# A change to a kernel

A Trainium2 kernel in Tile. Each change is traced through the code before it is run; then its result is given, and at the end why.

## The inputs

From the reference program:

~~~python
kernel_name = 'mk_seq_preln_d2_jaxref_r4_1acac3'
~~~

The reference program's inputs, by name, type and shape:

~~~text
L0_attn_x: float32 [4, 2048, 256]
L0_attn_ln1_w: float32 [256]
L0_attn_mu_r: float32 [256]
L0_attn_mu_k: float32 [256]
L0_attn_mu_v: float32 [256]
L0_attn_mu_w: float32 [256]
L0_attn_mu_g: float32 [256]
L0_attn_Wr: float32 [256, 256]
L0_attn_Wk: float32 [256, 256]
L0_attn_Wv: float32 [256, 256]
L0_attn_Wg: float32 [256, 256]
L0_attn_Wo: float32 [256, 256]
L0_attn_w0: float32 [256]
L0_attn_wA: float32 [256, 64]
L0_attn_wB: float32 [64, 256]
L0_attn_u: float32 [16, 16]
L0_attn_gn_w: float32 [16, 16]
L0_attn_gn_b: float32 [16, 16]
L0_attn_ln2_w: float32 [256]
L0_attn_ffn_w1: float32 [256, 1024]
L0_attn_ffn_w2: float32 [1024, 256]
L0_ffn_shared_up: float32 [2, 128, 256]
L0_ffn_shared_down: float32 [2, 256, 128]
L0_ffn_routed_up: float32 [16, 128, 256]
L0_ffn_routed_down: float32 [16, 256, 128]
L0_ffn_router_w: float32 [16, 256]
L1_attn_W_in: float32 [1024, 256]
L1_attn_W_conv: float32 [512, 1, 4]
L1_attn_b_conv: float32 [512]
L1_attn_W_x: float32 [32, 512]
L1_attn_W_dt: float32 [512, 512]
L1_attn_b_dt: float32 [512]
L1_attn_W_out: float32 [256, 512]
L1_attn_A_log: float32 [512, 16]
L1_attn_D: float32 [512]
L1_ffn_router_w0: float32 [256, 32]
L1_ffn_wg0: float32 [32, 256, 128]
L1_ffn_wu0: float32 [32, 256, 128]
L1_ffn_wd0: float32 [32, 128, 256]
L1_ffn_router_w1: float32 [256, 32]
L1_ffn_wg1: float32 [32, 256, 128]
L1_ffn_wu1: float32 [32, 256, 128]
L1_ffn_wd1: float32 [32, 128, 256]
~~~

## The kernel

This version passes the check below. Parts that the changes do not touch are left out, as marked.

~~~python
from contextlib import nullcontext
import numpy as np
import concourse.bacc as bacc
import concourse.bass as bass
import concourse.tile as tile
from concourse import mybir
from concourse._compat import with_exitstack
from concourse.bass_utils import run_bass_kernel_spmd
F32 = mybir.dt.float32
I32 = mybir.dt.int32
AF = mybir.ActivationFunctionType
ALU = mybir.AluOpType
AX = mybir.AxisListType
PSUM = bass.MemoryType.PSUM
DRAM = bass.MemoryType.DRAM
P = 128
D = 256
KC = D // P
TC = 512
S = TC // P
HD = 16
NFF = 1024
E0, K0, SH0 = 16, 4, 2
DI, NS, NCONV = 512, 16, 4
G = DI // P
E1, K1 = 32, 2
EPS_LN = 1e-5
EPS_RMS = 1e-6
C_ID, C_BLK, C_CEN, C_AVG, C_TRI, C_ONE = (i * P for i in range(6))
# ... lines 30 to 33 left out
QB = 32
NC = P // QB
# ... lines 36 to 38 left out
M_CONV, M_BC, M_BD, M_D, M_A = 0, 16, 20, 24, 28
# ... lines 40 to 45 left out
class Common:
    def __init__(self, tc, pool, consts):
# ... lines 48 to 50 left out
        self.eps = pool.tile([P, 3], F32, name="eps_sb")
        for i, v in enumerate((EPS_LN, EPS_RMS, 1.0)):
            self.nc.vector.memset(self.eps[:, i : i + 1], v)
        self.ident = self.c[:, C_ID : C_ID + P]
    def mat(self, col):
        return self.c[:, col : col + P]
    def stats(self, pool, xt):
        nc = self.nc
        st = pool.tile([P, S, 6], F32, name="bn_st")
        mv = pool.tile([P, S, 2], F32, name="bn_mv")
        for s in range(S):
            nc.vector.bn_stats(st[:, s, :], xt[:, s, :])
            nc.vector.bn_aggr(mv[:, s, :], st[:, s, :])
        return mv
    def rsqrt(self, pool, v, which, name):
        r = pool.tile([P, S], F32, name=name)
        self.nc.scalar.activation(r, v, AF.Sqrt, bias=self.eps[:, which : which + 1])
        self.nc.vector.reciprocal(r, r)
        return r
# ... lines 70 to 75 left out
    def to_features(self, psum, tok, put):
        for kc in range(KC):
            pt = psum.tile([P, TC], F32, tag="mm", name="pt")
            for s in range(S):
                self.nc.tensor.transpose(
                    pt[:, s * P : (s + 1) * P], tok[:, s, kc * P : (kc + 1) * P], self.ident
                )
            put(kc, pt)
@with_exitstack
def rwkv_phase(ctx, tc, cm, nb, nt, x_in, x_out, w):
    nc = tc.nc
    wp = ctx.enter_context(tc.tile_pool(name="a_w", bufs=1))
    p1 = ctx.enter_context(tc.tile_pool(name="a_1", bufs=1))
    p2 = ctx.enter_context(tc.tile_pool(name="a_2", bufs=2))
    sm = ctx.enter_context(tc.tile_pool(name="a_s", bufs=3))
    psum = ctx.enter_context(tc.tile_pool(name="a_ps", bufs=4, space=PSUM))
    pacc = ctx.enter_context(tc.tile_pool(name="a_acc", bufs=2, space=PSUM))
    dram = ctx.enter_context(tc.tile_pool(name="a_dr", bufs=3, space=DRAM))
# ... lines 94 to 112 left out
    state = wp.tile([P, nb, KC, HD], F32, name="a_state")
    nc.vector.memset(state, 0.0)
    def col(v, kc):
        return vec[:, v + kc : v + kc + 1]
    def project(name, xm, put):
        for mc in range(KC):
            pp = psum.tile([P, TC], F32, tag="mm", name=f"p_{name}")
            for kc in range(KC):
                nc.tensor.matmul(
                    pp, sq[name][:, kc, mc * P : (mc + 1) * P], xm[:, kc, :],
                    start=(kc == 0), stop=(kc == KC - 1),
                )
            put(mc, pp)
    def front(b, t):
        xt = p2.tile([P, S, D], F32, name="a_x")
        nc.sync.dma_start(xt, x_in(b, t).rearrange("(s p) d -> p s d", p=P))
        mv = cm.stats(sm, xt)
        rs = cm.rsqrt(sm, mv[:, :, 1], 0, "a_rs")
# ... lines 131 to 134 left out
        xn = p2.tile([P, S, D], F32, name="a_xn")
# ... lines 136 to 166 left out
        pl = psum.tile([P, TC], F32, tag="mm", name="p_lora")
        for kc in range(KC):
# ... lines 169 to 174 left out
            pw = psum.tile([P, TC], F32, tag="mm", name="p_w")
            nc.tensor.matmul(pw, wb[:, mc * P : (mc + 1) * P], tw, start=True, stop=True)
            nc.scalar.activation(d[:, mc, :], pw, AF.Exp, bias=col(V_W0, mc))
        nc.scalar.activation(d, d, AF.Exp, scale=-1.0)
        return xt, xn, r, k, v, d, g, vd
    JB, JS = 8, 4
    def back(b, t, xt, xn, r, k, v, d, g, vd):
        acc = pacc.tile([P, KC, TC], F32, tag="acc", name="a_acc")
        for half in range(KC):
# ... lines 184 to 215 left out
        for half in range(KC):
# ... lines 217 to 220 left out
            pb = psum.tile([P, TC], F32, tag="mm", name="p_bonus")
            nc.tensor.matmul(pb, cm.mat(C_BLK), ruk, start=True, stop=True)
            nc.vector.tensor_tensor(ruk, pb, v[:, half, :], ALU.mult)
            oh = o[:, half, :]
            nc.vector.tensor_tensor(oh, acc[:, half, :], ruk, ALU.add)
            pc = psum.tile([P, TC], F32, tag="mm", name="p_cen")
            nc.tensor.matmul(pc, cm.mat(C_CEN), oh, start=True, stop=True)
            s2 = p2.tile([P, TC], F32, name="a_s2")
            nc.scalar.activation(s2, pc, AF.Square)
            pv = psum.tile([P, TC], F32, tag="mm", name="p_var")
            nc.tensor.matmul(pv, cm.mat(C_AVG), s2, start=True, stop=True)
            nc.scalar.activation(s2, pv, AF.Sqrt, bias=cm.eps[:, 0:1])
            nc.vector.reciprocal(s2, s2)
            nc.vector.tensor_tensor(oh, pc, s2, ALU.mult)
            nc.vector.tensor_scalar(oh, oh, col(V_GNW, half), col(V_GNB, half), ALU.mult, ALU.add)
            nc.vector.tensor_tensor(oh, oh, g[:, half, :], ALU.mult)
        po = pacc.tile([P, S, D], F32, tag="acc", name="a_po")
        for s in range(S):
            for kc in range(KC):
                nc.tensor.matmul(
                    po[:, s, :], o[:, kc, s * P : (s + 1) * P], sq["Wo"][:, kc, :],
                    start=(kc == 0), stop=(kc == KC - 1),
                )
        x1 = p1.tile([P, S, D], F32, name="a_x1")
        nc.vector.tensor_tensor(x1, po, xn, ALU.add)
        mv = cm.stats(sm, x1)
        ms = sm.tile([P, S], F32, name="a_ms")
        nc.vector.tensor_tensor(ms, mv[:, :, 0], mv[:, :, 0], ALU.mult)
        nc.vector.tensor_tensor(ms, ms, mv[:, :, 1], ALU.add)
        rs = cm.rsqrt(sm, ms, 1, "a_rs")
        h2n = p1.tile([P, S, D], F32, name="a_h2n")
        for s in range(S):
            nc.vector.tensor_scalar_mul(h2n[:, s, :], x1[:, s, :], rs[:, s : s + 1])
        h2 = p1.tile([P, KC, TC], F32, name="a_h2")
        cm.to_features(
            psum, h2n,
            lambda kc, pt: nc.scalar.activation(h2[:, kc, :], pt, AF.Copy, scale=col(V_LN2, kc)),
        )
        nc.gpsimd.tensor_tensor(x1, x1, xt, ALU.add)
        a = p1.tile([P, NFF // P, TC], F32, name="a_act")
        for fc in range(NFF // P):
            pf = psum.tile([P, TC], F32, tag="mm", name="p_f1")
            for kc in range(KC):
                nc.tensor.matmul(
                    pf, w1[:, kc, fc * P : (fc + 1) * P], h2[:, kc, :],
                    start=(kc == 0), stop=(kc == KC - 1),
                )
            nc.scalar.activation(a[:, fc, :], pf, AF.Gelu)
        pf = pacc.tile([P, S, D], F32, tag="acc", name="a_pf")
# ... lines 270 to 275 left out
        nc.vector.tensor_tensor(x1, pf, x1, ALU.add)
        nc.sync.dma_start(x_out(b, t).rearrange("(s p) d -> p s d", p=P), x1)
    pipeline(nb, nt, front, back)
def pipeline(nb, nt, front, back):
    ahead = None
    for t in range(nt):
        for b in range(nb):
            got = front(b, t)
            if ahead is not None:
                back(*ahead)
            ahead = (b, t, *got)
    back(*ahead)
@with_exitstack
def moe_phase(ctx, tc, cm, nb, nt, x_in, x_out, w, beside=None):
    nc = tc.nc
    ne = SH0 + E0
    wp = ctx.enter_context(tc.tile_pool(name="b_w", bufs=1))
    p2 = ctx.enter_context(tc.tile_pool(name="b_2", bufs=2))
    p3 = ctx.enter_context(tc.tile_pool(name="b_3", bufs=3))
    sm = ctx.enter_context(tc.tile_pool(name="b_s", bufs=3))
    psum = ctx.enter_context(tc.tile_pool(name="b_ps", bufs=4, space=PSUM))
    pacc = ctx.enter_context(tc.tile_pool(name="b_acc", bufs=2, space=PSUM))
    dram = ctx.enter_context(tc.tile_pool(name="b_dr", bufs=3, space=DRAM))
    router = wp.tile([P, KC, E0], F32, name="b_router")
    nc.scalar.dma_start(router, w["router"].rearrange("(c p) e -> p c e", p=P))
    up = wp.tile([P, ne, KC, P], F32, name="b_up")
    nc.scalar.dma_start(up, w["up"].rearrange("e (c p) m -> p e c m", p=P))
    down = wp.tile([P, ne, D], F32, name="b_down")
    nc.scalar.dma_start(down, w["down"].rearrange("e p d -> p e d"))
    def front(b, t):
        if beside is not None:
            beside(b, t)
        xt = p2.tile([P, S, D], F32, name="b_x")
        nc.sync.dma_start(xt, x_in(b, t).rearrange("(s p) d -> p s d", p=P))
        mv = cm.stats(sm, xt)
        rs = cm.rsqrt(sm, mv[:, :, 1], 0, "b_rs")
        xn = p2.tile([P, S, D], F32, name="b_xn")
        cm.normalize(xn, xt, mv, rs)
        y = p2.tile([P, KC, TC], F32, name="b_y")
        cm.to_features(psum, xn, lambda kc, pt: nc.scalar.copy(y[:, kc, :], pt))
        pl = psum.tile([P, S, E0], F32, tag="mm", name="p_logit")
        for s in range(S):
            for kc in range(KC):
                nc.tensor.matmul(
                    pl[:, s, :], y[:, kc, s * P : (s + 1) * P], router[:, kc, :],
                    start=(kc == 0), stop=(kc == KC - 1),
                )
        prob = softmax(nc, sm, pl, S, E0, "b_prob")
        left = sm.tile([P, S, E0], F32, name="b_left")
        nc.vector.tensor_copy(left, prob)
        for _ in range(K0):
            _, hot = first_max(cm, sm, left, S, E0, "b_hot")
            nc.vector.scalar_tensor_tensor(left, hot, -4.0, left, ALU.mult, ALU.add)
        gate = sm.tile([P, S, E0], F32, name="b_gate")
        nc.vector.scalar_tensor_tensor(gate, left, -1.0, prob, ALU.is_lt, ALU.mult)
        pg = psum.tile([E0, TC], F32, tag="mm", name="p_gate")
        for s in range(S):
            nc.tensor.transpose(pg[:, s * P : (s + 1) * P], gate[:, s, :], cm.ident)
        gt = sm.tile([E0, TC], F32, name="b_gt")
        nc.scalar.copy(gt, pg)
        gd = dram.tile([E0, TC], F32, name="b_gd")
        nc.sync.dma_start(gd, gt)
        return xt, y, gd
    GB = 4
    def back(b, t, xt, y, gd):
        acc = pacc.tile([P, S, D], F32, tag="acc", name="b_acc")
        def down_proj(e, act):
            for s in range(S):
                nc.tensor.matmul(
                    acc[:, s, :], act[:, s * P : (s + 1) * P], down[:, e, :],
                    start=(e == 0 and s % 2 == 0), stop=(e == ne - 1), skip_group_check=True,
                )
        ahead = None
        for e in range(ne):
            r = e - SH0
            if r >= 0 and r % GB == 0:
                gb = p2.tile([P, GB, TC], F32, name="b_gb")
                nc.sync.dma_start(
                    gb.rearrange("p e t -> p (e t)"), bcast_dram(gd[r : r + GB, :], P)
                )
            pu = psum.tile([P, TC], F32, tag="mm", name="p_up")
            for kc in range(KC):
                nc.tensor.matmul(
                    pu, up[:, e, kc, :], y[:, kc, :], start=(kc == 0), stop=(kc == KC - 1)
                )
            act = p3.tile([P, TC], F32, name="b_act")
            nc.scalar.activation(act, pu, AF.Gelu)
            if r >= 0:
                nc.vector.tensor_tensor(act, act, gb[:, r % GB, :], ALU.mult)
            if ahead is not None:
                down_proj(*ahead)
            ahead = (e, act)
        down_proj(*ahead)
        xo = p2.tile([P, S, D], F32, name="b_xo")
        nc.vector.tensor_tensor(xo, acc, xt, ALU.add)
        nc.sync.dma_start(x_out(b, t).rearrange("(s p) d -> p s d", p=P), xo)
    pipeline(nb, nt, front, back)
def softmax(nc, pool, logits, n, ne, name):
    mx = pool.tile([P, n], F32, name=f"{name}_mx")
    nc.vector.tensor_reduce(mx, logits, AX.X, ALU.max)
    p = pool.tile([P, n, ne], F32, tag=name, name=name)
    nc.vector.tensor_tensor(p, logits, mx.unsqueeze(2).to_broadcast([P, n, ne]), ALU.subtract)
    nc.scalar.activation(p, p, AF.Exp)
    nc.vector.tensor_reduce(mx, p, AX.X, ALU.add)
    nc.vector.reciprocal(mx, mx)
    nc.vector.tensor_tensor(p, p, mx.unsqueeze(2).to_broadcast([P, n, ne]), ALU.mult)
    return p
def first_max(cm, pool, v, n, ne, name):
    nc = cm.nc
    hot = pool.tile([P, n, ne], F32, name=name)
    m = pool.tile([P, n], F32, name=f"{name}_m")
    i = pool.tile([P, n], F32, name=f"{name}_i")
    iota = cm.c[:, C_IOTA : C_IOTA + ne].unsqueeze(1).to_broadcast([P, n, ne])
    nc.vector.tensor_reduce(m, v, AX.X, ALU.max)
    nc.vector.tensor_tensor(hot, v, m.unsqueeze(2).to_broadcast([P, n, ne]), ALU.is_equal)
    nc.vector.scalar_tensor_tensor(hot, hot, -64.0, iota, ALU.mult, ALU.add)
    nc.vector.tensor_reduce(i, hot, AX.X, ALU.min)
    nc.vector.tensor_tensor(hot, hot, i.unsqueeze(2).to_broadcast([P, n, ne]), ALU.is_equal)
    return m, hot
@with_exitstack
def mamba_phase(ctx, tc, cm, nb, nt, x_in, x_out, xn_out, logits, w):
    nc = tc.nc
    wp = ctx.enter_context(tc.tile_pool(name="c_w", bufs=1))
# ... lines 399 to 404 stand in the diff
    pacc = ctx.enter_context(tc.tile_pool(name="c_acc", bufs=1, space=PSUM))
    dram = ctx.enter_context(tc.tile_pool(name="c_dr", bufs=3, space=DRAM))
    NM = NS // NC
    vec = wp.tile([P, M_END], F32, name="c_vec")
    nc.scalar.dma_start(vec, w["mvec"])
    red = wp.tile([P, QB], F32, name="c_red")
    nc.scalar.dma_start(red, w["consts"][:, C_RED:C_END])
    win = wp.tile([P, KC, 2 * DI], F32, name="c_win")
    nc.scalar.dma_start(win, w["W_in"].rearrange("(c p) n -> p c n", p=P))
    wx = wp.tile([P, G, NS], F32, name="c_wx")
    nc.scalar.dma_start(wx, w["W_x"].rearrange("(c p) n -> p c n", p=P))
    wdt = wp.tile([P, G, DI], F32, name="c_wdt")
    nc.scalar.dma_start(wdt, w["W_dt"].rearrange("(c p) n -> p c n", p=P))
    wout = wp.tile([P, G, D], F32, name="c_wout")
    nc.scalar.dma_start(wout, w["W_out"].rearrange("(c p) n -> p c n", p=P))
    router = wp.tile([P, KC, 2 * E1], F32, name="c_router")
    nc.scalar.dma_start(router, w["router1"].rearrange("(c p) n -> p c n", p=P))
    am = wp.tile([P, G * NS], F32, name="c_A")
    nc.scalar.activation(am, vec[:, M_A : M_A + G * NS], AF.Exp)
    nc.vector.tensor_scalar_mul(am, am, -1.0)
    one = wp.tile([P, 2], F32, name="c_one")
    nc.vector.memset(one[:, 0:1], 1.0)
    nc.vector.memset(one[:, 1:2], -1.0)
    ones = cm.mat(C_ONE)[0:1, 0:1].to_broadcast([1, TC])
    bdt = wp.tile([1, DI], F32, name="c_bdt")
    nc.scalar.dma_start(bdt, w["b_dt"])
    dd_w = wp.tile([P, G, P], F32, name="c_Dw")
    for g in range(G):
        nc.vector.tensor_scalar_mul(dd_w[:, g, :], cm.ident, vec[:, M_D + g : M_D + g + 1])
    past = wp.tile([P, nb, G, NCONV - 1], F32, name="c_past")
    nc.vector.memset(past, 0.0)
    state = wp.tile([P, nb, G, NM, NC], F32, name="c_state")
# ... lines 437 to 585 stand in the diff
def grouped_phase(ctx, tc, cm, nt, x_in, xn_in, logits, xs, x_out, w):
    nc = tc.nc
    nblk = blocks(nt)
    keep = ctx.enter_context(tc.tile_pool(name="d_k", bufs=1))
    wnp = ctx.enter_context(tc.tile_pool(name="d_wn", bufs=nt // S))
    dram = ctx.enter_context(tc.tile_pool(name="d_dr", bufs=1, space=DRAM))
    wn = []
    for q in range(nt // S):
        wn.append(wnp.tile([P, S, D], F32, name="d_wn"))
        nc.scalar.dma_start(wn[q], xn_in(q).rearrange("(s p) d -> p s d", p=P))
    pos = [keep.tile([P, 2 * nt], I32, name=f"d_pos{k}") for k in range(K1)]
    wgt = [keep.tile([P, 2 * nt], F32, name=f"d_wgt{k}") for k in range(K1)]
    owner = keep.tile([1, 2, nblk], I32, name="d_owner")
    route(tc, cm, nt, nblk, logits, pos, wgt, owner)
    for g in range(2):
        for i in range(nt):
            for k in range(K1):
                put = nc.gpsimd.indirect_dma_start(
                    out=xs[g][:],
                    out_offset=bass.IndirectOffsetOnAxis(
                        ap=pos[k][:, g * nt + i : g * nt + i + 1], axis=0
                    ),
                    in_=wn[i // S][:, i % S, :],
                    in_offset=None,
                )
                if i + k > 0:
                    tc.declare_no_dep(put.ins, group=f"put{g}", reason="rows are distinct")
                tc.add_to_no_dep_group(f"put{g}", put.ins)
    accp = ctx.enter_context(tc.tile_pool(name="d_a", bufs=1))
    acc = accp.tile([P, nt, D], F32, name="d_acc")
    for q in range(nt // S):
        nc.scalar.dma_start(
            acc[:, q * S : (q + 1) * S, :], x_in(q).rearrange("(s p) d -> p s d", p=P)
        )
    p2 = ctx.enter_context(tc.tile_pool(name="d_2", bufs=2))
    p3 = ctx.enter_context(tc.tile_pool(name="d_3", bufs=3))
    wp = ctx.enter_context(tc.tile_pool(name="d_w", bufs=2 * S))
    yp = ctx.enter_context(tc.tile_pool(name="d_y", bufs=8))
    psum = ctx.enter_context(tc.tile_pool(name="d_ps", bufs=4, space=PSUM))
    pacc = ctx.enter_context(tc.tile_pool(name="d_acc", bufs=2, space=PSUM))
    ys = [dram.tile([nblk * P, D], F32, name=f"d_ys{g}") for g in range(2)]
    loads = []
    def hidden(g, q):
        xb = p3.tile([P, S, D], F32, name="d_xb")
        nc.sync.dma_start(
            xb, xs[g][q * S * P : (q + 1) * S * P, :].rearrange("(s p) d -> p s d", p=P)
        )
        ws = []
        for j in range(S):
            i = q * S + j
            ws.append(wp.tile([P, 6 * P], F32, name="d_wb"))
            with tc.issue_after(loads[-1].ins) if loads else nullcontext():
                e = nc.sync.value_load(owner[0:1, g, i : i + 1], min_val=0, max_val=E1 - 1)
            loads.append(
                nc.sync.dma_start(
                    ws[j], w[f"experts{g}"][bass.ds(e, 1), :, :].rearrange("o p n -> p (o n)")
                )
            )
        xt = p2.tile([P, KC, TC], F32, name="d_xt")
        cm.to_features(psum, xb, lambda kc, pt: nc.vector.tensor_copy(xt[:, kc, :], pt))
        pg, pu = (psum.tile([P, TC], F32, tag="mm", name=f"p_{n}") for n in ("gate", "up"))
        for j in range(S):
            cols = slice(j * P, (j + 1) * P)
            for m, pp in enumerate((pg, pu)):
                for kc in range(KC):
                    c = (m * KC + kc) * P
                    nc.tensor.matmul(
                        pp[:, cols], ws[j][:, c : c + P], xt[:, kc, cols],
                        start=(kc == 0), stop=(kc == KC - 1),
                    )
        h = p2.tile([P, TC], F32, name="d_h")
        nc.scalar.activation(h, pg, AF.Silu)
        nc.vector.tensor_tensor(h, h, pu, ALU.mult)
        return h, ws
    def finish(g, q, h, ws):
        po = pacc.tile([P, S, D], F32, name="p_down")
        for j in range(S):
            nc.tensor.matmul(
                po[:, j, :], h[:, j * P : (j + 1) * P], ws[j][:, 4 * P : 6 * P],
                start=True, stop=True,
            )
        yb = p2.tile([P, S, D], F32, name="d_yb")
        nc.scalar.copy(yb, po)
# ... lines 669 to 671 left out
    def combine(g, i):
        for k in range(K1):
            c = g * nt + i
            y = yp.tile([P, D], F32, name="d_y")
            nc.gpsimd.indirect_dma_start(
# ... lines 677 to 679 left out
                in_offset=bass.IndirectOffsetOnAxis(ap=pos[k][:, c : c + 1], axis=0),
            )
            nc.vector.scalar_tensor_tensor(
                acc[:, i, :], y, wgt[k][:, c : c + 1], acc[:, i, :], ALU.mult, ALU.add
# ... lines 684 to 697 left out
    for i in range(nt):
        combine(1, i)
        if i % S == S - 1:
            q = i // S
            nc.sync.dma_start(
                x_out(q).rearrange("(s p) d -> p s d", p=P), acc[:, q * S : (q + 1) * S, :]
            )
@with_exitstack
def route(ctx, tc, cm, nt, nblk, logits, pos, wgt, owner):
    nc = tc.nc
    n = 2 * nt
    pool = ctx.enter_context(tc.tile_pool(name="r_1", bufs=1))
    psum = ctx.enter_context(tc.tile_pool(name="r_ps", bufs=4, space=PSUM))
    lg = pool.tile([P, 2, nt, E1], F32, tag="r_a", name="r_lg")
    for g in range(2):
        nc.sync.dma_start(lg[:, g, :, :], logits[:, :, g * E1 : (g + 1) * E1])
    prob = softmax(nc, pool, lg.rearrange("p g i e -> p (g i) e"), n, E1, "r_prob")
    hots = []
    for k in range(K1):
        top, hot = first_max(cm, pool, prob, n, E1, f"r_hot{k}")
        hots.append(hot)
        nc.vector.tensor_scalar_mul(wgt[k], top, 0.5)
        if k + 1 < K1:
            nc.vector.scalar_tensor_tensor(prob, hot, -4.0, prob, ALU.mult, ALU.add)
    both = pool.tile([P, n, E1], F32, tag="r_b", name="r_both")
    nc.vector.tensor_tensor(both, hots[0], hots[1], ALU.add)
    row = pool.tile([P, n, E1], F32, tag="r_a", name="r_row")
    tot = pool.tile([P, 2 * E1, nt], F32, tag="r_prob", name="r_tot")
    m = min(TC // E1, nt)
    for c in range(0, n, m):
        pr = psum.tile([P, m, E1], F32, name="p_rank")
        src = both[:, c : c + m, :].rearrange("p i e -> p (i e)")
        nc.tensor.matmul(
            pr.rearrange("p i e -> p (i e)"), cm.mat(C_TRI), src, start=True, stop=True
        )
        nc.scalar.copy(row[:, c : c + m, :], pr)
        pt = psum.tile([P, m, E1], F32, name="p_tot")
        nc.tensor.matmul(
            pt.rearrange("p i e -> p (i e)"), cm.mat(C_ONE), src, start=True, stop=True
        )
        g, i = c // nt, c % nt
        nc.scalar.copy(
            tot[:, g * E1 : (g + 1) * E1, i : i + m].rearrange("p e i -> p i e"), pt
        )
    go = pool.tile([P, 2 * E1, nt], F32, name="r_go")
    nc.vector.memset(go, 1.0)
    nc.vector.memset(go[:, :, 0:1], 0.0)
    upto = pool.tile([P, 2 * E1, nt], F32, name="r_upto")
    nc.vector.tensor_tensor_scan(
        upto.rearrange("p e i -> p (e i)"), go.rearrange("p e i -> p (e i)"),
        tot.rearrange("p e i -> p (e i)"), 0.0, ALU.mult, ALU.add,
# ... lines 749 to 751 left out
    nc.vector.tensor_tensor(
        go, upto[:, :, nt - 1 : nt].to_broadcast([P, 2 * E1, nt]),
        first.unsqueeze(1).to_broadcast([P, 2 * E1, nt]), ALU.is_gt,
    )
    nb = pool.tile([P, 2 * E1], F32, name="r_nb")
    nc.vector.tensor_reduce(nb, go, AX.X, ALU.add)
    ends = pool.tile([P, 2 * E1], F32, name="r_ends")
    for g in range(2):
        e = slice(g * E1, (g + 1) * E1)
        nc.vector.tensor_tensor_scan(
            ends[:, e], cm.mat(C_ONE)[:, :E1], nb[:, e], 0.0, ALU.mult, ALU.add
# ... lines 763 to 770 left out
    for g in range(2):
        rows = row[:, g * nt : (g + 1) * nt, :]
# ... lines 773 to 790 left out
def layers(tc, nb, nt, w, out):
# ... lines 792 to 795 left out
    rows = blocks(tiles) * P
    with (
        tc.tile_pool(name="const", bufs=1) as pool,
        tc.tile_pool(name="between", bufs=1, space=DRAM) as dram,
    ):
        cm = Common(tc, pool, w["consts"])
# ... lines 802 to 806 left out
        x1, x2, x3, xn = (chunks(name) for name in ("x1", "x2", "x3", "xn"))
        logits = dram.tile([P, tiles, 2 * E1], F32, name="logits_dr")
        xs = [dram.tile([rows, D], F32, name=f"xs{g}_dr") for g in range(2)]
# ... lines 810 to 879 left out
def kernel(**inputs):
# ... lines 881 to 884 left out
    args = {
# ... lines 886 to 895 left out
~~~

## The check

Each version is built for the chip and then run in the instruction-level simulator with its race detector on. The run must end, and the outputs must be finite and agree with the reference within bounds. A version can fail by a data race, a semaphore race, a deadlock, NaN or inf, wrong values, a read of memory that it has not written, or a refusal by the build. The simulator fills memory that was never written with NaN and refuses most reads of bytes that still belong to an earlier tile. Tile gives a tile its slot at its first write; tiles of one tag take their slots in the order in which the code first writes them, while other ready work may be reordered; a deadlock over slots is found when the kernel is built.

## Change 1, to the kernel above

~~~diff
--- before.py
+++ after.py
@@ -399,6 +399,7 @@
     p1 = ctx.enter_context(tc.tile_pool(name="c_1", bufs=1))
     p2 = ctx.enter_context(tc.tile_pool(name="c_2", bufs=2))
     p3 = ctx.enter_context(tc.tile_pool(name="c_3", bufs=3))
+    p4 = ctx.enter_context(tc.tile_pool(name="c_4", bufs=4))
     sm = ctx.enter_context(tc.tile_pool(name="c_s", bufs=3))
     psum = ctx.enter_context(tc.tile_pool(name="c_ps", bufs=3, space=PSUM))
     pda = ctx.enter_context(tc.tile_pool(name="c_pda", bufs=4, space=PSUM))
@@ -437,149 +438,321 @@
     nc.vector.memset(state, 0.0)
     def col(v, i):
         return vec[:, v + i : v + i + 1]
-    def normalized(xt, name):
-        mv = cm.stats(sm, xt)
-        rs = cm.rsqrt(sm, mv[:, :, 1], 0, "c_rs")
-        sh = sm.tile([P, S], F32, name="c_sh")
+    def rows(ap):
+        return ap.rearrange("(s p) d -> p s d", p=P)
+    def moments(mv, name):
+        rs = sm.tile([P, S], F32, name=f"{name}_rs")
+        nc.scalar.activation(rs, mv[:, :, 1], AF.Ln, bias=cm.eps[:, 0:1])
+        nc.scalar.activation(rs, rs, AF.Exp, scale=-0.5)
+        return rs
+    def shift(mv, rs, name):
+        sh = sm.tile([P, S], F32, name=f"{name}_sh")
         nc.vector.scalar_tensor_tensor(sh, mv[:, :, 0], -1.0, rs, ALU.mult, ALU.mult)
-        out = p1.tile([P, S, D], F32, tag="c_n", name=name)
-        for s in range(S):
-            nc.scalar.activation(
-                out[:, s, :], xt[:, s, :], AF.Identity, bias=sh[:, s : s + 1],
-                scale=rs[:, s : s + 1],
-            )
+        return sh
+    def normal(out, x, s, rs, sh):
+        nc.scalar.activation(
+            out[:, s, :], x[:, s, :], AF.Identity, bias=sh[:, s : s + 1], scale=rs[:, s : s + 1]
+        )
+    def transposes(x, kc):
+        pt = psum.tile([P, TC], F32, tag="mm", name="pt")
+        for s in range(S):
+            nc.tensor.transpose(
+                pt[:, s * P : (s + 1) * P], x[:, s, kc * P : (kc + 1) * P], cm.ident
+            )
+        return pt
+    def copies(name, src, n, over):
+        out = p2.tile([P, n, TC], F32, name=name)
+        ap = bass.AP(
+            src.tensor, src.offset, [[over[0] * TC, NC], [over[1] * TC, QB], [1, n * TC]]
+        )
+        nc.sync.dma_start(out.rearrange("p n t -> p (n t)"), ap)
         return out
-    def front(b, t):
-        xt = p2.tile([P, S, D], F32, name="c_x")
-        nc.sync.dma_start(xt, x_in(b, t).rearrange("(s p) d -> p s d", p=P))
-        xn = normalized(xt, "c_xn")
-        z = p1.tile([P, KC, TC], F32, name="c_z")
-        cm.to_features(psum, xn, lambda kc, pt: nc.scalar.copy(z[:, kc, :], pt))
-        def project(n):
+    STEPS = G * NS
+    AHEAD = STEPS + 16
+    H = NCONV - 1
+    plan = {}
+    def at(step, fn, *args):
+        plan.setdefault(step, []).append((fn, args))
+    def front(n, c):
+        b, t = n % nb, n // nb
+        f = n * STEPS - AHEAD
+        def load():
+            c["x"] = p3.tile([P, S, D], F32, name="c_x")
+            nc.sync.dma_start(c["x"], rows(x_in(b, t)))
+            c["st"] = sm.tile([P, S, 6], F32, name="bn_st")
+            c["mv"] = sm.tile([P, S, 2], F32, name="bn_mv")
+        def stats(s):
+            nc.vector.bn_stats(c["st"][:, s, :], c["x"][:, s, :])
+            nc.vector.bn_aggr(c["mv"][:, s, :], c["st"][:, s, :])
+        def scale():
+            c["rs"] = moments(c["mv"], "c")
+        def move():
+            c["sh"] = shift(c["mv"], c["rs"], "c")
+            c["xn"] = p1.tile([P, S, D], F32, tag="c_n", name="c_xn")
+        def turn(kc):
+            c["pt"] = transposes(c["xn"], kc)
+        def turned(kc):
+            if kc == 0:
+                c["z"] = p1.tile([P, KC, TC], F32, tag="c_z", name="c_z")
+            nc.scalar.copy(c["z"][:, kc, :], c["pt"])
+        def project(i):
             pp = psum.tile([P, TC], F32, tag="mm", name="p_in")
             for kc in range(KC):
                 nc.tensor.matmul(
-                    pp, win[:, kc, n * P : (n + 1) * P], z[:, kc, :],
+                    pp, win[:, kc, i * P : (i + 1) * P], c["z"][:, kc, :],
                     start=(kc == 0), stop=(kc == KC - 1),
                 )
-            return pp
-        H = NCONV - 1
-        xs = p2.tile([P, G, TC], F32, name="c_xs")
-        for g in range(G):
+            c["pp"] = pp
+        def taken(g):
             xc = p2.tile([P, TC + H], F32, name="c_xc")
             nc.scalar.copy(xc[:, 0:H], past[:, b, g, :])
-            pp = project(g)
-            nc.scalar.copy(xc[:, H : TC + H], pp)
+            nc.scalar.copy(xc[:, H : TC + H], c["pp"])
+            cv = psum.tile([P, TC], F32, tag="mm", name="p_cv")
+            nc.scalar.activation(cv, c["pp"], AF.Copy, scale=col(M_CONV, g * NCONV + H))
             nc.scalar.copy(past[:, b, g, :], xc[:, TC : TC + H])
-            cv = psum.tile([P, TC], F32, tag="mm", name="p_cv")
-            nc.scalar.activation(cv, pp, AF.Copy, scale=col(M_CONV, g * NCONV + H))
+            c["xc"], c["cv"] = xc, cv
+        def conv(g, i):
+            if g == i == 0:
+                c["xs"] = p2.tile([P, G, TC], F32, name="c_xs")
+            out = c["xs"][:, g, :] if i == H - 1 else c["cv"]
+            nc.vector.scalar_tensor_tensor(
+                out, c["xc"][:, i : TC + i], col(M_CONV, g * NCONV + i), c["cv"],
+                ALU.mult, ALU.add,
+            )
+        def silu_x():
+            for g in range(G):
+                nc.scalar.activation(
+                    c["xs"][:, g, :], c["xs"][:, g, :], AF.Silu, bias=col(M_BC, g)
+                )
+            nc.scalar.preload_act_table_set("natural_log_exp_and_others")
+        def taken_res(g):
+            if g == 0:
+                c["res"] = p2.tile([P, G, TC], F32, name="c_res")
+            nc.scalar.copy(c["res"][:, g, :], c["pp"])
+        def silu_res():
+            for g in range(G):
+                nc.scalar.activation(c["res"][:, g, :], c["res"][:, g, :], AF.Silu)
+            nc.scalar.preload_act_table_set("natural_log_exp_and_others")
+        def b_of():
+            pb = psum.tile([NS, TC], F32, tag="mm", name="p_B")
+            for g in range(G):
+                nc.tensor.matmul(
+                    pb, wx[:, g, :], c["xs"][:, g, :], start=(g == 0), stop=(g == G - 1)
+                )
+            c["pb"] = pb
+        def b_out():
+            bt = p1.tile([NS, TC], F32, name="c_bt")
+            nc.scalar.copy(bt, c["pb"])
+            c["bd"] = dram.tile([NS, TC], F32, name="c_bd")
+            nc.scalar.dma_start(c["bd"], bt)
+        def b_in():
+            c["bb"] = copies("c_bb", c["bd"][:, :], NM, (NM, 0))
+        def dt_of(g, half):
+            if half == 0:
+                c["pd", g] = psum.tile([P, TC], F32, tag="mm", name="p_dt")
+            for k in range(2 * half, 2 * half + 2):
+                nc.tensor.matmul(
+                    c["pd", g], wdt[:, k, g * P : (g + 1) * P], c["xs"][:, k, :],
+                    start=(k == 0), stop=False,
+                )
+            if half == 1:
+                nc.tensor.matmul(
+                    c["pd", g], bdt[:, g * P : (g + 1) * P], ones, start=False, stop=True
+                )
+        def soft(g, i):
+            if i == 0:
+                c["e", g] = p2.tile([P, TC], F32, name="c_e")
+                nc.scalar.activation(c["e", g], c["pd", g], AF.Abs)
+            elif i == 1:
+                nc.scalar.activation(c["e", g], c["e", g], AF.Exp, scale=-1.0)
+            elif i == 2:
+                c["up"] = p1.tile([P, TC], F32, name="c_up")
+                nc.scalar.activation(c["up"], c["e", g], AF.Identity, bias=one[:, 0:1])
+            elif i == 3:
+                c["ln"] = p1.tile([P, TC], F32, name="c_ln")
+                nc.scalar.activation(c["ln"], c["up"], AF.Ln)
+            else:
+                nc.scalar.activation(c["up"], c["up"], AF.Identity, bias=one[:, 1:2])
+        def logs(g):
+            nc.gpsimd.tensor_tensor(c["e", g], c["e", g], c["up"], ALU.subtract)
+            nc.gpsimd.tensor_tensor(c["e", g], c["e", g], c["ln"], ALU.add)
+        def dt(g):
+            c["dt", g] = p2.tile([P, TC], F32, name="c_dt")
+            nc.vector.scalar_tensor_tensor(
+                c["dt", g], c["pd", g], 0.0, c["e", g], ALU.max, ALU.add
+            )
+        def dx(g):
+            c["dx", g] = p2.tile([P, TC], F32, name="c_dx")
+            nc.gpsimd.tensor_tensor(c["dx", g], c["dt", g], c["xs"][:, g, :], ALU.mult)
+        def put(g, k):
+            if g == k == 0:
+                c["sd"] = dram.tile([G, 2, QB, NC, TC], F32, name="c_sd")
+            nc.scalar.dma_start(
+                c["sd"][g, k].rearrange("i q t -> q i t"), c[("dt", "dx")[k], g]
+            )
+        at(f - 12, load)
+        for s in range(S):
+            at(f + s, stats, s)
+        at(f + 5, scale)
+        at(f + 6, move)
+        for s in range(S):
+            at(f + 8 + s // 2, lambda s=s: normal(c["xn"], c["x"], s, c["rs"], c["sh"]))
+        for kc in range(KC):
+            at(f + 11 + 3 * kc, turn, kc)
+            at(f + 13 + 3 * kc, turned, kc)
+        for g in range(G):
+            k = f + 18 + 3 * g
+            at(k, project, g)
+            at(k + 2, taken, g)
             for i in range(H):
-                nc.vector.scalar_tensor_tensor(
-                    cv, xc[:, i : TC + i], col(M_CONV, g * NCONV + i), cv, ALU.mult, ALU.add
-                )
-            nc.scalar.activation(xs[:, g, :], cv, AF.Silu, bias=col(M_BC, g))
-        res = p2.tile([P, G, TC], F32, name="c_res")
+                at(k + 3 + i, conv, g, i)
+        at(f + 34, silu_x)
         for g in range(G):
-            nc.scalar.activation(res[:, g, :], project(G + g), AF.Silu)
-        pb = psum.tile([NS, TC], F32, tag="mm", name="p_B")
+            at(f + 30 + 3 * g, project, G + g)
+            at(f + 32 + 3 * g, taken_res, g)
+        at(f + 46, silu_res)
+        at(f + 42, b_of)
+        at(f + 46, b_out)
+        at(f + 54, b_in)
         for g in range(G):
-            nc.tensor.matmul(pb, wx[:, g, :], xs[:, g, :], start=(g == 0), stop=(g == G - 1))
-        bt = p1.tile([NS, TC], F32, name="c_bt")
-        nc.scalar.copy(bt, pb)
-        bd = dram.tile([NS, TC], F32, name="c_bd")
-        nc.scalar.dma_start(bd, bt)
-        sd = dram.tile([G, 2, QB, NC, TC], F32, name="c_sd")
-        for g in range(G):
-            pd = psum.tile([P, TC], F32, tag="mm", name="p_dt")
-            for c in range(G):
-                nc.tensor.matmul(
-                    pd, wdt[:, c, g * P : (g + 1) * P], xs[:, c, :],
-                    start=(c == 0), stop=False,
-                )
+            k = f + 44 + 6 * g
+            at(k, dt_of, g, 0)
+            at(k + 2, dt_of, g, 1)
+            for i in range(5):
+                at(k + 6 + i, soft, g, i)
+            at(k + 11, logs, g)
+            at(k + 14, dt, g)
+            at(k + 15, dx, g)
+            at(k + 16, put, g, 0)
+            at(k + 19, put, g, 1)
+    def back(n, c):
+        b, t = n % nb, n // nb
+        f = n * STEPS
+        def steps_in(g):
+            c["dtr", g] = copies("c_dtr", c["sd"][g, 0], NC, (0, NC))
+        def inputs_in(g):
+            c["dxr", g] = copies("c_dxr", c["sd"][g, 1], NC, (0, NC))
+        def enter(g, m):
+            c["u", g, m] = p4.tile([P, NC, TC], F32, name="c_u")
+            nc.gpsimd.tensor_tensor(
+                c["u", g, m], c["dxr", g],
+                c["bb"][:, m : m + 1, :].to_broadcast([P, NC, TC]), ALU.mult,
+            )
+        def decay(i):
+            g, q = i // NS, i % NC
+            c["da", i] = pda.tile([P, TC], F32, name="c_da")
+            nc.scalar.activation(
+                c["da", i], c["dtr", g][:, q, :], AF.Exp, scale=am[:, i : i + 1]
+            )
+        def scan(i):
+            g, m, q = i // NS, i % NS // NC, i % NC
+            u = c["u", g, m][:, q, :]
+            nc.vector.tensor_tensor_scan(
+                u, c["da", i], u, state[:, b, g, m, q : q + 1], ALU.mult, ALU.add
+            )
+        def keep(g, m):
+            nc.scalar.copy(state[:, b, g, m, :], c["u", g, m][:, :, TC - 1])
+        def begin(g):
+            c["acc"] = pacc.tile([P, TC], F32, name="p_y")
             nc.tensor.matmul(
-                pd, bdt[:, g * P : (g + 1) * P], ones, start=False, stop=True
-            )
-            dt = p2.tile([P, TC], F32, name="c_dt")
-            e = p2.tile([P, TC], F32, name="c_e")
-            nc.scalar.activation(e, pd, AF.Abs)
-            nc.scalar.activation(e, e, AF.Exp, scale=-1.0)
-            up = p1.tile([P, TC], F32, name="c_up")
-            nc.scalar.activation(up, e, AF.Identity, bias=one[:, 0:1])
-            ln = p1.tile([P, TC], F32, name="c_ln")
-            nc.scalar.activation(ln, up, AF.Ln)
-            nc.scalar.activation(up, up, AF.Identity, bias=one[:, 1:2])
-            nc.gpsimd.tensor_tensor(e, e, up, ALU.subtract)
-            nc.gpsimd.tensor_tensor(e, e, ln, ALU.add)
-            nc.vector.scalar_tensor_tensor(dt, pd, 0.0, e, ALU.max, ALU.add)
-            dx = p2.tile([P, TC], F32, name="c_dx")
-            nc.gpsimd.tensor_tensor(dx, dt, xs[:, g, :], ALU.mult)
-            nc.scalar.dma_start(sd[g, 0].rearrange("i q t -> q i t"), dt)
-            nc.scalar.dma_start(sd[g, 1].rearrange("i q t -> q i t"), dx)
-        return xt, xs, res, bd, sd
-    def copies(pool, name, src, n, over):
-        out = pool.tile([P, n, TC], F32, name=name)
-        ap = bass.AP(
-            src.tensor, src.offset, [[over[0] * TC, NC], [over[1] * TC, QB], [1, n * TC]]
-        )
-        nc.sync.dma_start(out.rearrange("p n t -> p (n t)"), ap)
-        return out
-    def back(b, t, xt, xs, res, bd, sd):
-        bb = copies(p2, "c_bb", bd[:, :], NM, (NM, 0))
-        y = p1.tile([P, G, TC], F32, name="c_y")
-        for g in range(G):
-            dtr = copies(p3, "c_dtr", sd[g, 0], NC, (0, NC))
-            dxr = copies(p3, "c_dxr", sd[g, 1], NC, (0, NC))
-            acc = pacc.tile([P, TC], F32, name="p_y")
-            nc.tensor.matmul(
-                acc, dd_w[:, g, :], xs[:, g, :], start=True, stop=False, skip_group_check=True
-            )
-            for m in range(NM):
-                u = p3.tile([P, NC, TC], F32, name="c_u")
-                nc.gpsimd.tensor_tensor(
-                    u, dxr, bb[:, m : m + 1, :].to_broadcast([P, NC, TC]), ALU.mult
-                )
-                for q in range(NC):
-                    i = (g * NM + m) * NC + q
-                    da = pda.tile([P, TC], F32, name="c_da")
-                    nc.scalar.activation(da, dtr[:, q, :], AF.Exp, scale=am[:, i : i + 1])
-                    nc.vector.tensor_tensor_scan(
-                        u[:, q, :], da, u[:, q, :], state[:, b, g, m, q : q + 1],
-                        ALU.mult, ALU.add,
-                    )
-                nc.scalar.copy(state[:, b, g, m, :], u[:, :, TC - 1])
-                for q in range(NC):
+                c["acc"], dd_w[:, g, :], c["xs"][:, g, :], start=True, stop=False,
+                skip_group_check=True,
+            )
+        def add(g, m):
+            for q in range(NC):
+                nc.tensor.matmul(
+                    c["acc"][q * QB : (q + 1) * QB, :], red, c["u", g, m][:, q, :],
+                    start=False, stop=(m == NM - 1), skip_group_check=True,
+                )
+        def gated(g):
+            if g == 0:
+                c["y"] = p1.tile([P, G, TC], F32, name="c_y")
+            nc.vector.tensor_tensor(c["y"][:, g, :], c["acc"], c["res"][:, g, :], ALU.mult)
+        def out_of(h):
+            if h == 0:
+                c["xo"] = p1.tile([P, S, D], F32, name="c_xo")
+            c["po", h] = psum.tile([P, 2, D], F32, tag="mm", name="p_out")
+            for s in range(2):
+                for g in range(G):
+                    k = (2 * h + s) * P
                     nc.tensor.matmul(
-                        acc[q * QB : (q + 1) * QB, :], red, u[:, q, :],
-                        start=False, stop=(m == NM - 1), skip_group_check=True,
-                    )
-            nc.vector.tensor_tensor(y[:, g, :], acc, res[:, g, :], ALU.mult)
-        xo = p1.tile([P, S, D], F32, name="c_xo")
-        for h in range(0, S, 2):
-            po = psum.tile([P, 2, D], F32, tag="mm", name="p_out")
-            for s in range(h, h + 2):
-                for g in range(G):
-                    nc.tensor.matmul(
-                        po[:, s - h, :], y[:, g, s * P : (s + 1) * P], wout[:, g, :],
+                        c["po", h][:, s, :], c["y"][:, g, k : k + P], wout[:, g, :],
                         start=(g == 0), stop=(g == G - 1),
                     )
-            nc.vector.tensor_tensor(xo[:, h : h + 2, :], po, xt[:, h : h + 2, :], ALU.add)
-        nc.sync.dma_start(x_out(b, t).rearrange("(s p) d -> p s d", p=P), xo)
-        wn = normalized(xo, "c_wn")
-        nc.scalar.dma_start(xn_out(b, t).rearrange("(s p) d -> p s d", p=P), wn)
-        wt = p1.tile([P, KC, TC], F32, tag="c_z", name="c_wt")
-        cm.to_features(psum, wn, lambda kc, pt: nc.scalar.copy(wt[:, kc, :], pt))
-        pl = psum.tile([P, S, 2 * E1], F32, tag="mm", name="p_logit")
-        for s in range(S):
-            for kc in range(KC):
-                nc.tensor.matmul(
-                    pl[:, s, :], wt[:, kc, s * P : (s + 1) * P], router[:, kc, :],
-                    start=(kc == 0), stop=(kc == KC - 1),
-                )
-        lg = sm.tile([P, S, 2 * E1], F32, name="c_lg")
-        nc.scalar.copy(lg, pl)
-        i = (b * nt + t) * S
-        nc.scalar.dma_start(logits[:, i : i + S, :], lg)
-    pipeline(nb, nt, front, back)
+        def summed(h):
+            r = slice(2 * h, 2 * h + 2)
+            nc.vector.tensor_tensor(c["xo"][:, r, :], c["po", h], c["x"][:, r, :], ALU.add)
+        def store():
+            nc.sync.dma_start(rows(x_out(b, t)), c["xo"])
+            c["st"] = sm.tile([P, S, 6], F32, name="bn_st")
+            c["mv"] = sm.tile([P, S, 2], F32, name="bn_mv")
+        def stats(s):
+            nc.vector.bn_stats(c["st"][:, s, :], c["xo"][:, s, :])
+            nc.vector.bn_aggr(c["mv"][:, s, :], c["st"][:, s, :])
+        def scale():
+            c["rs"] = moments(c["mv"], "c")
+        def move():
+            c["sh"] = shift(c["mv"], c["rs"], "c")
+            c["wn"] = p1.tile([P, S, D], F32, tag="c_n", name="c_wn")
+        def store_wn():
+            nc.scalar.dma_start(rows(xn_out(b, t)), c["wn"])
+        def turn(kc):
+            c["pt"] = transposes(c["wn"], kc)
+        def turned(kc):
+            if kc == 0:
+                c["wt"] = p1.tile([P, KC, TC], F32, tag="c_z", name="c_wt")
+            nc.scalar.copy(c["wt"][:, kc, :], c["pt"])
+        def logit():
+            c["pl"] = psum.tile([P, S, 2 * E1], F32, tag="mm", name="p_logit")
+            for s in range(S):
+                for kc in range(KC):
+                    nc.tensor.matmul(
+                        c["pl"][:, s, :], c["wt"][:, kc, s * P : (s + 1) * P], router[:, kc, :],
+                        start=(kc == 0), stop=(kc == KC - 1),
+                    )
+        def logit_out():
+            lg = sm.tile([P, S, 2 * E1], F32, name="c_lg")
+            nc.scalar.copy(lg, c["pl"])
+            i = (b * nt + t) * S
+            nc.scalar.dma_start(logits[:, i : i + S, :], lg)
+        for g in range(G):
+            k = f + NS * g
+            at(k - 14, inputs_in, g)
+            at(k - 13, steps_in, g)
+            at(k + 4, begin, g)
+            for m in range(NM):
+                at(k + NC * m - 8, enter, g, m)
+                at(k + NC * m + 5, keep, g, m)
+                at(k + NC * m + 5, add, g, m)
+            at(k + NS + 3, gated, g)
+        for i in range(STEPS):
+            at(f + i - 3, decay, i)
+            at(f + i, scan, i)
+        e = f + STEPS
+        for h in range(2):
+            at(e + 4 + 4 * h, out_of, h)
+            at(e + 8 + 4 * h, summed, h)
+        at(e + 13, store)
+        for s in range(S):
+            at(e + 13 + s, stats, s)
+        at(e + 18, scale)
+        at(e + 20, move)
+        for s in range(S):
+            at(e + 21 + s // 2, lambda s=s: normal(c["wn"], c["xo"], s, c["rs"], c["sh"]))
+        at(e + 23, store_wn)
+        for kc in range(KC):
+            at(e + 24 + 3 * kc, turn, kc)
+            at(e + 26 + 3 * kc, turned, kc)
+        at(e + 30, logit)
+        at(e + 34, logit_out)
+    for n in range(nb * nt):
+        c = {}
+        front(n, c)
+        back(n, c)
+    with tc.manual_schedule():
+        for step in sorted(plan):
+            for fn, args in plan[step]:
+                fn(*args)
 def blocks(nt):
     return K1 * nt + E1
 @with_exitstack
~~~

### Trace

1. The diff, in order.
   - Hunk 1 adds pool `p4` ("c_4", bufs=4).
   - Hunk 2 removes `normalized`. It adds `moments` (`Ln`, then `Exp` with scale -0.5), `shift`, `normal` and `transposes`, and `copies` now always draws from `p2`.
   - The old `front` and `back` become closures filed under steps in `plan`, sharing one dict `c` per chunk.
   - `c_x` moves p2 to p3, `c_u` p3 to p4, `c_dtr` and `c_dxr` p3 to p2.
   - `silu_x` and `silu_res` batch the Silus and call `preload_act_table_set`.
   - `pipeline` is replaced by `with tc.manual_schedule()`, which walks `sorted(plan)`.

2. Numbers. NC = 128/32 = 4, NM = 4, G = 4, so STEPS = 64 and AHEAD = 80. For chunk n, front has f = 64n-80 and back has f = 64n, e = 64n+64. Within one step the order is that of the `at` calls: chunk by chunk, front before back. Each chunk gets a fresh `c` as an argument, so no closure sees another chunk's dict.

3. Space. `c_u`, `c_dtr` and `c_dxr` are 4·512·4 = 8 KiB a slot; `c_x` is 4 KiB. The change is +8 -8 -8 +4 = -4 KiB per partition. PSUM keeps 3 + 4 + 1 = 8 banks. Space closes.

4. Does any key get read before it is written, or overwritten too soon? `pp` is written at f+18+3g and read by `taken` at f+20+3g. The result projections run at f+30+3g and are read at f+32+3g. `cv` and `xc` are replaced by `taken(1)` at f+23, the step in which `conv(0, 2)` still reads them. The loop files `conv(0, 2)` during g=0, before `taken(1)` during g=1, so the old tile is used. `up` and `ln` of g are last read by `logs` at k+11; the next g writes `up` at k+14. In back, `store` and `stats(0)` share e+13, with `store` filed first. `c["x"]` is not replaced. These hold.

5. Is three slots of tag "mm" enough when code order is kept? Let x count from front's f, modulo 64. Back's e+y falls at x = y+16, and back(n), filed earlier, runs before front(n+2) there.
   - x=20: `out_of(0)` with p_in0 live, then cv0: three. `taken(0)` frees p_in0.
   - x=21: p_in1, cv0, out0: three.
   - x=23: `conv(0, 2)` frees cv0 before cv1 is written: p_in1, out0, cv1.
   - x=24: `summed(0)` is filed before `out_of(1)`, so out0 ends first; then p_in2, giving cv1, out1, p_in2.
   - x=26 and 27: cv1 ends, then cv2 and p_in3: at most three. out1 ends at 28.
   - x=30 to 41: one result tile, with cv3 until 32 and back's first pt from 40.
   - x=42: back's `turned(0)` ends its pt, then pb. x=43: second pt. x=44: pd0 makes three. x=45 ends pt.
   - x=46: `logit` makes pb, pd0, pl; `b_out` then ends pb. x=50: `logit_out` ends pl before pd1.
   - x=56: pd0, pd1, pd2. pd0 ends at 58, so pd3 at 62 makes three.
   - pd1 ends at 64, pd2 at 70, pd3 at 76; next chunk's pt at 75 meets only pd3.
   
   The count never exceeds three in free-pool allocation, although a strict rotation would hit pd0 at x=56. Slots come from those released, so this closes.

6. Other PSUM. `c_da` i is written at i-3 and read by `scan` at i; tile i+4 is written at i+1. Four suffice, over chunk borders too. `p_y` begins at 16g+4, adds at 16g+5, 9, 13, 17, and `gated` reads at 16g+19; the next `begin` is at 16g+20. Across chunks it is 67 against 68. Its first matmul covers all 128 partitions with start, so the quadrant adds find their bits set and accumulate.

7. SBUF rings, first / middle / last.
   - `c_u` tile j: written at 4j-8, last read at 4j+5; tile j+4 at 4j+8.
   - `c_dtr`: loaded at 16g-13, last `decay` at 16g+12; slot returns at 16g+19. `c_dxr`: 16g-14, last `enter` 16g+4.
   - `c_x`: 64n-92 to 64n+76; tile n+3 at 64n+100.
   - `c_xs`: first written at x=23, so 64n-57; last read by `begin(3)` at 64n+52; tile n+2 at 64n+71.
   - `c_res`: last read 64n+67; tile n+2 at 64n+80. `c_bb`: last read 64n+52, against 64n+102.
   - `c_e`: g ends at k+14, g+2 starts at k+18. `c_dt` and `c_dx` end at k+16 and k+19, against k+26 and k+27.
   - `c_z` is read to x=39; `c_wt`, sharing the slot, starts at 42 and ends at 46. `c_n`: xn 8–14, wn 37–43.
   - `c_y`: last read at 72, next write 83. `c_xo`: 72 to 86, next write 136.
   
   Every slot release precedes the reuse in code order, so waits point backward only, on the in-order engine queues as well as between them.

8. DRAM round trips. `put(g, 0)` is at 64n-20+6g and `put(g, 1)` at 64n-17+6g. Readers: `inputs_in` 64n-14+16g, `steps_in` 64n-13+16g. For g=0, -17 precedes -14; for g=3, 1 precedes 34. `c_bd` is written at f+46 and read at f+54. Queue order on the DMA engines does not show here that the write has landed before the read, but these are tiles tracked by the scheduler, which puts the wait in.

9. Carried state. `keep(g, m)` at 16g+4m+5 follows scans 16g+4m to +3. The next chunk with the same `b` scans the same columns 64·nb steps later. `past` is read, then rewritten, within each `taken`; the next chunk's `taken` is 64 steps on. Both carry the right values.

10. Operands. `logs`, `dx` and `enter` run on GpSimd with SBUF tiles only. `conv`, `dt`, `gated` and `summed` have one PSUM tensor input each. `cv` is written to PSUM as float32. The dt group is split over two steps, but other matmuls between go to other banks, so its bits stay. Legal.

11. Values. Silu now reads `xs` after `conv(3, 2)` at f+32, with the same bias, at f+34, before `b_of` at f+42. exp(-0.5·ln(var+eps)) equals the old reciprocal root; var+eps is positive. The Trainium skill gives exp errors of hundreds of ULP at most (ScalarE: Activation LUTs), near 2e-5; as a per-token factor it scales a router row evenly and barely touches the top two. The same page puts both functions in `natural_log_exp_and_others`.

12. Unseen: the implementation of `manual_schedule` and of `preload_act_table_set`. No printed line shows either refusing this use.

13. Weighing. No fault follows from the printed lines. The riskiest new access is the fourth "mm" demand around x=20–28, closed by `at(e + 8 + 4 * h, summed, h)` being filed for h=0 before `out_of` for h=1, and by `conv` being filed before the next `taken`. The forecast is a pass, with remaining risk in the unseen scheduling call.

Verdict before the run: it passes the check (chance of passing: 80 in 100).

### Result

The version passed the check.

## Why change 1 passed

A near version produced NaN or inf:

~~~text
NonfiniteError: c_sd_11568 has 262144 nan elements, 100%
~~~

From that version to this one:

~~~diff
--- before.py
+++ after.py
@@ -718,6 +718,6 @@
         for g in range(G):
             k = f + NS * g
-            at(k - 20, inputs_in, g)
-            at(k - 16, steps_in, g)
+            at(k - 14, inputs_in, g)
+            at(k - 13, steps_in, g)
             at(k + 4, begin, g)
             for m in range(NM):
~~~

The DRAM round trip with the smallest margin is the bounce through `c_sd`. A read there gets the data only if its `put` is emitted earlier, because the schedule walks `sorted(plan)` and a dependency can only point to a write already traced.

`put(g, 1)` falls at (64n-80) + 44 + 6g + 19 = 64n-17+6g, and `put(g, 0)` at 64n-20+6g. `at(k - 14, inputs_in, g)` reads half 1 at 64n-14+16g, three steps after its write for g=0. `at(k - 13, steps_in, g)` reads half 0 at 64n-13, seven steps after. Later g have more room: 64n+2 against 64n-11 for g=1.

In the near version `at(k - 20, inputs_in, g)` put the g=0 read at 64n-20, before the write at 64n-17, so no edge could order it after that write. The message fits: `copies` reads 4·32·2048 = 262144 elements, four replicas of one 65536-element `c["sd"][0, 1]`, all NaN, "100%". At k-20, g=1 would already read at 64n-4, after its write, so only g=0 breaks. Moving `steps_in` from k-16 to k-13 was not needed for this: 64n-16 already follows 64n-20.

The never-written NaN rule comes from the check and the message; the order comes from the code.

The trace in hindsight. Step 8 decided it: it compares `put` with its readers and finds "-17 precedes -14", the very margin that the near version lacked. Step 13 ranked the "mm" slots as riskiest; the near run instead points to the `c_sd` bounce, which step 8 had closed. The result settles the doubts left in steps 12 and 13: three "mm" slots suffice, and `manual_schedule` and `preload_act_table_set` accept this use. Step 8's wait "put in" by the scheduler is supported by the pass. Step 11's accuracy estimate was a partial guess, omitting `Ln` error; the outputs agreed within the bounds. No run here shows chip behaviour.

To carry over. When a pipeline is rewritten as hand-numbered emission steps, compute for each DRAM round trip the step of every `put` and of the read of that same half, at the first g where the margin is smallest, and check that the write is emitted first.
